# Semaphore bookkeeping of the per-round `Round` class, with its `finished` and `gather` helpers

A Trainium2 kernel in raw Bass, reviewed for correctness before it was run.

## The reference

~~~python
import numpy as np
import jax
import jax.numpy as jnp
def _softmax(x, axis=-1):
    return jax.nn.softmax(x, axis=axis)
def _gelu(x):
    return jax.nn.gelu(x, approximate=True)
def _silu(x):
    return jax.nn.silu(x)
def _sigmoid(x):
    return jax.nn.sigmoid(x)
def _layernorm(x, axis=-1, eps=1e-05):
    m = jnp.mean(x, axis=axis, keepdims=True)
    v = jnp.var(x, axis=axis, keepdims=True)
    return (x - m) / jnp.sqrt(v + eps)
def _scatter_add(tgt, idx, src, axis=0):
    return tgt.at[idx].add(src)
def _segment_sum(src, seg, n):
    return jax.ops.segment_sum(src, seg, n)
kernel_name = 'mk_gnn_resnorm_d4_gnn_r64_a06242'
def setup_inputs(seed: int=0):
    np.random.seed(seed)
    _w = jnp.asarray
    def _rec_inputs():
        import jax
        import jax.numpy as jnp
        _gk = jax.random.key(seed)
        x = -0.0001006 + 1 * jax.random.normal(jax.random.fold_in(_gk, 1), (100000, 96), jnp.float32)
        src = jax.random.randint(jax.random.fold_in(_gk, 2), (25000,), 0, 100000, jnp.int32)
        dst = jax.random.randint(jax.random.fold_in(_gk, 3), (25000,), 0, 100000, jnp.int32)
        _o = jnp.argsort(dst, stable=True)
        src = src[_o]
        dst = dst[_o]
        return (x, src, dst)
    x, src, dst = _rec_inputs()
    def _L0_gnn_setup():
        import jax, jax.numpy as jnp
        import numpy as np
        N_NODES = 50000
        N_EDGES = 12500
        D_IN = 96
        D_OUT = 96
        K_HOPS = 4
        key = jax.random.key(seed)
        k1, k2, k3, k4, k5 = jax.random.split(key, 5)
        x = jax.random.normal(k1, (N_NODES, D_IN), dtype=jnp.float32)
        row = jax.random.randint(k2, (N_EDGES,), 0, N_NODES)
        col = jax.random.randint(k3, (N_EDGES,), 0, N_NODES)
        edge_index = jnp.stack([row, col], axis=0).astype(jnp.int64)
        bound = 1.0 / np.sqrt(K_HOPS * D_IN)
        weight = jax.random.uniform(k4, (K_HOPS, D_IN, D_OUT), dtype=jnp.float32, minval=-bound, maxval=bound)
        bias = jax.random.uniform(k5, (D_OUT,), dtype=jnp.float32, minval=-bound, maxval=bound)
        return {'x': x, 'edge_index': edge_index, 'weight': weight, 'bias': bias}
    _L0_gnn_all = _L0_gnn_setup()
    _L0_gnn_in = {k: v for k, v in _L0_gnn_all.items() if k in ('weight', 'bias')}
    del _L0_gnn_all
    def _L1_gnn_setup():
        import jax, jax.numpy as jnp
        import numpy as np
        N_NODES = 50000
        N_EDGES = 12500
        D = 96
        DEPTH = 2
        key = jax.random.key(seed)
        ks = jax.random.split(key, 8)
        scale = 1.0 / np.sqrt(D)
        x = jax.random.normal(ks[0], (N_NODES, D), dtype=jnp.float32)
        W0 = jax.random.normal(ks[1], (DEPTH, D, D), dtype=jnp.float32) * scale
        b0 = jnp.zeros((DEPTH, D), dtype=jnp.float32)
        W1 = jax.random.normal(ks[2], (DEPTH, D, D), dtype=jnp.float32) * scale
        b1 = jnp.zeros((DEPTH, D), dtype=jnp.float32)
        W2 = jax.random.normal(ks[3], (DEPTH, 2 * D, D), dtype=jnp.float32) * (1.0 / np.sqrt(2 * D))
        b2 = jnp.zeros((DEPTH, D), dtype=jnp.float32)
        edge_src = jax.random.randint(ks[4], (N_EDGES,), 0, N_NODES, dtype=jnp.int64 if jax.config.jax_enable_x64 else jnp.int32)
        edge_dst = jnp.sort(jax.random.randint(ks[5], (N_EDGES,), 0, N_NODES, dtype=jnp.int64 if jax.config.jax_enable_x64 else jnp.int32))
        return {'x': x, 'W0': W0, 'b0': b0, 'W1': W1, 'b1': b1, 'W2': W2, 'b2': b2, 'edge_src': edge_src, 'edge_dst': edge_dst}
    _L1_gnn_all = _L1_gnn_setup()
    _L1_gnn_in = {k: v for k, v in _L1_gnn_all.items() if k in ('W0', 'b0', 'W1', 'b1', 'W2', 'b2')}
    del _L1_gnn_all
    def _L2_gnn_setup():
        import jax, jax.numpy as jnp
        import numpy as np
        N_NODES = 50000
        N_EDGES = 12500
        D_IN = 96
        D_OUT = 96
        key = jax.random.key(seed)
        k1, k2, k3, k4 = jax.random.split(key, 4)
        x = jax.random.normal(k1, (N_NODES, D_IN), dtype=jnp.float32)
        edge_index = jax.random.randint(k2, (2, N_EDGES), 0, N_NODES, dtype=jnp.int64)
        W = jax.random.normal(k3, (D_IN, D_OUT), dtype=jnp.float32) * (1.0 / np.sqrt(D_IN))
        b = jax.random.normal(k4, (D_OUT,), dtype=jnp.float32) * 0.01
        return {'x': x, 'edge_index': edge_index, 'W': W, 'b': b}
    _L2_gnn_all = _L2_gnn_setup()
    _L2_gnn_in = {k: v for k, v in _L2_gnn_all.items() if k in ('W', 'b')}
    del _L2_gnn_all
    def _L3_gnn_setup():
        import jax, jax.numpy as jnp
        import numpy as np
        EPS = 1e-07
        BETA = 1.0
        key = jax.random.key(seed)
        k1, k2, k3, k4 = jax.random.split(key, 4)
        N, E, D_IN, D_OUT = (50000, 12500, 96, 96)
        feat = jax.random.normal(k1, (N, D_IN), dtype=jnp.float32)
        src = jax.random.randint(k2, (E,), 0, N, dtype=jnp.int32)
        dst = jax.random.randint(k3, (E,), 0, N, dtype=jnp.int32)
        W = jax.random.normal(k4, (D_IN, D_OUT), dtype=jnp.float32) / np.sqrt(D_IN)
        b = jnp.zeros((D_OUT,), dtype=jnp.float32)
        return {'feat': feat, 'src': src, 'dst': dst, 'W': W, 'b': b}
    _L3_gnn_all = _L3_gnn_setup()
    _L3_gnn_in = {k: v for k, v in _L3_gnn_all.items() if k in ('W', 'b')}
    del _L3_gnn_all
    return {'x': x, 'src': src, 'dst': dst, 'L0_gnn_weight': _L0_gnn_in['weight'], 'L0_gnn_bias': _L0_gnn_in['bias'], 'L1_gnn_W0': _L1_gnn_in['W0'], 'L1_gnn_b0': _L1_gnn_in['b0'], 'L1_gnn_W1': _L1_gnn_in['W1'], 'L1_gnn_b1': _L1_gnn_in['b1'], 'L1_gnn_W2': _L1_gnn_in['W2'], 'L1_gnn_b2': _L1_gnn_in['b2'], 'L2_gnn_W': _L2_gnn_in['W'], 'L2_gnn_b': _L2_gnn_in['b'], 'L3_gnn_W': _L3_gnn_in['W'], 'L3_gnn_b': _L3_gnn_in['b']}
def reference(x, src, dst, L0_gnn_weight, L0_gnn_bias, L1_gnn_W0, L1_gnn_b0, L1_gnn_W1, L1_gnn_b1, L1_gnn_W2, L1_gnn_b2, L2_gnn_W, L2_gnn_b, L3_gnn_W, L3_gnn_b):
    import jax
    import jax.numpy as jnp
    def _L0_gnn_ref(x, edge_index, weight, bias):
        import jax, jax.numpy as jnp
        import numpy as np
        N_NODES = 50000
        N_EDGES = 12500
        D_IN = 96
        D_OUT = 96
        K_HOPS = 4
        row, col = (edge_index[0], edge_index[1])
        n = x.shape[0]
        ew = jnp.ones((row.shape[0],), dtype=x.dtype)
        deg = jax.ops.segment_sum(ew, row, num_segments=n)
        dinv = jnp.where(deg > 0, jax.lax.rsqrt(jnp.maximum(deg, 1e-12)), 0.0)
        norm = -dinv[row] * ew * dinv[col]
        def prop(h):
            return jax.ops.segment_sum(norm[:, None] * h[col], row, num_segments=n)
        k_hops = weight.shape[0]
        tx0 = x
        out = tx0 @ weight[0]
        tx1 = prop(x)
        out = out + tx1 @ weight[1]
        for k in range(2, k_hops):
            tx2 = 2.0 * prop(tx1) - tx0
            out = out + tx2 @ weight[k]
            tx0, tx1 = (tx1, tx2)
        return out + bias
    def _L1_gnn_ref(x, W0, b0, W1, b1, W2, b2, edge_src, edge_dst):
        import jax, jax.numpy as jnp
        import numpy as np
        N_NODES = 50000
        N_EDGES = 12500
        D = 96
        DEPTH = 2
        n = x.shape[0]
        depth = W0.shape[0]
        for i in range(depth):
            h_self = x @ W1[i] + b1[i]
            h_nb = x @ W0[i] + b0[i]
            agg = jax.ops.segment_sum(h_nb[edge_src], edge_dst, num_segments=n)
            x = jnp.concatenate([h_self, agg], axis=-1) @ W2[i] + b2[i]
            x = x / jnp.std(x, axis=-1, ddof=1, keepdims=True)
        return x
    def _L2_gnn_ref(x, edge_index, W, b):
        import jax, jax.numpy as jnp
        import numpy as np
        N_NODES = 50000
        N_EDGES = 12500
        D_IN = 96
        D_OUT = 96
        num_nodes = x.shape[0]
        src, dst = (edge_index[0], edge_index[1])
        messages = x[src] @ W + b
        out = jax.ops.segment_sum(messages, dst, num_segments=num_nodes)
        deg = jax.ops.segment_sum(jnp.ones((dst.shape[0],), dtype=x.dtype), dst, num_segments=num_nodes)
        deg = jnp.clip(deg, 1.0, None)
        return out / deg[:, None]
    def _L3_gnn_ref(feat, src, dst, W, b):
        import jax, jax.numpy as jnp
        import numpy as np
        EPS = 1e-07
        BETA = 1.0
        N = feat.shape[0]
        m = jax.nn.relu(feat[src]) + EPS
        logits = BETA * m
        seg_max = jax.ops.segment_max(logits, dst, num_segments=N)
        ex = jnp.exp(logits - seg_max[dst])
        denom = jax.ops.segment_sum(ex, dst, num_segments=N)
        a = ex / denom[dst]
        msg = jax.ops.segment_sum(a * m, dst, num_segments=N)
        feats = feat + msg
        return feats @ W + b
    edge_index = jnp.stack([src, dst])
    x = _layernorm(x + _L0_gnn_ref(x, edge_index, L0_gnn_weight, L0_gnn_bias), axis=-1)
    x = _layernorm(x + _L1_gnn_ref(x, L1_gnn_W0, L1_gnn_b0, L1_gnn_W1, L1_gnn_b1, L1_gnn_W2, L1_gnn_b2, src, dst), axis=-1)
    x = _layernorm(x + _L2_gnn_ref(x, edge_index, L2_gnn_W, L2_gnn_b), axis=-1)
    x = _layernorm(x + _L3_gnn_ref(x, src, dst, L3_gnn_W, L3_gnn_b), axis=-1)
    return x
_drawn_inputs = setup_inputs
def setup_inputs(seed=0):
    import zlib
    import numpy as np
    out = dict(_drawn_inputs(seed))
    spreads = {'L1_gnn_b0': (0.0, 0.327),
     'L1_gnn_b1': (0.0, 0.1),
     'L1_gnn_b2': (0.0, 0.1),
     'L3_gnn_b': (0.0, 0.1)}
    factors = {'L2_gnn_b': 8.0}
    for name, (base, spread) in spreads.items():
        noise = np.random.default_rng([zlib.crc32(name.encode()), seed]).standard_normal(out[name].shape)
        drawn = base * np.exp(spread * noise) if base else spread * noise
        out[name] = jnp.asarray(drawn.astype(out[name].dtype))
    for name, factor in factors.items():
        out[name] = (out[name] * factor).astype(out[name].dtype)
    return out
~~~

## The kernel before

This version passed the check below.

Parts that the change does not touch are left out, as marked.

~~~python
import numpy as np
import concourse.bass as bass
from concourse import mybir
from contextlib import ExitStack
F32 = mybir.dt.float32
I32 = mybir.dt.int32
ALU = mybir.AluOpType
ACT = mybir.ActivationFunctionType
AX = mybir.AxisListType
P = 128
N, D, E = 100000, 96, 25000
D1 = D + 1
SORT = 32768
SORT_BITS = 15
SORT_COLS = SORT // P
TILES = -(-E // P)
EP = TILES * P
W = 7
GROUPS = TILES // W
PAIRS = GROUPS // 2
GE = W * P
NONE_ROW = EP
FAR = float(1 << 20)
DP, DT = 125, 8
DROWS = DP * DT
CREDIT = 16
LN_EPS = 1e-5
MSG_EPS = 1e-7
class Steps:
    def __init__(self, sem, start, names, unit=1):
        self.sem, self.start, self.names, self.unit = sem, start, names, unit
        self.n = 0
    def at(self, i, name, back=0):
        k = self.start + (self.names.index(name) + 1 - back * len(self.names)) * self.unit
        return i * (len(self.names) * self.unit) + k
    def done(self, instruction, name):
        assert self.names[self.n % len(self.names)] == name, (name, self.names[self.n % len(self.names)])
        self.n += 1
        return instruction.then_inc(self.sem, self.unit)
    def end(self, rounds):
        return self.start + rounds * len(self.names) * self.unit
def weave(*programs):
    programs = list(programs)
# ... lines 44 to 49 left out
def gnn_program(nc, x, src, dst, cheb_w, cheb_b, sage_w0, sage_b0, sage_w1, sage_b1, sage_w2, sage_b2,
                mean_w, mean_b, soft_w, soft_b, out):
    ctx = ExitStack()
    with ctx:
        def sb(name, shape, dt=F32):
            return ctx.enter_context(nc.sbuf_tensor(name, shape, dt))
        def sem(name):
            return ctx.enter_context(nc.semaphore(name))
        def dram(name, shape):
            return nc.dram_tensor(name, shape, F32, kind="Internal").ap()
# ... lines 60 to 65 left out
        agg_d = [dram(f"agg_table{k}", [EP + 1, D]) for k in range(3)]
        r_d = [dram(f"src_rows{k}", [GROUPS, P, W * D]) for k in range(3)]
        t_d = [dram(f"dst_rows{k}", [GROUPS, P, W * D]) for k in range(4)]
        ident = sb("ident", [P, P])
        zrow = sb("zrow", [1, D])
# ... lines 71 to 99 left out
        DS = 4
# ... lines 101 to 112 left out
        GB = pair("GB", [P, W, D])
        RB = pair("RB", [P, W, D1])
        TB = pair("TB", [P, W, D])
        TH = pair("TH", [P, W, D])
        RH = pair("RH", [P, W, D1])
        AR = pair("AR", [P, W, D])
        OR = pair("OR", [P, W, D])
# ... lines 120 to 124 left out
        FL = pair("FL", [D1, GE])
        SC = pair("SC", [D1, GE])
        XT = [sb(f"XT{k}", [D1, GE]) for k in range(2)]
        MX = pair("MX", [P, GE + 1])
        DEN = pair("DEN", [P, GE])
        NUM = pair("NUM", [P, GE])
        MB = sb("MB", [P, GE])
        DEC = sb("DEC", [P, GE])
        EX = sb("EX", [P, GE])
        QQ = sb("QQ", [P, GE])
        MS = sb("MS", [P, GE])
        K = [DEN[0][:, 0:512], NUM[0][:, 0:512]]
        V = [DEN[1][:, 0:512], NUM[1][:, 0:512]]
        MASK = [MB[:, 0:512], DEC[:, 0:512]]
        DIF = EX[:, 0:512]
        KPREV, KNEXT, LOCAL, CPROD, CONT = QQ[:, 0:512], MS[:, 0:512], MX[0][:, 0:512], MX[1][:, 0:512], EX[:, 0:512]
        SIDX, CNT = MB[:, 0:512], DEC[:, 0:512]
        fill = TH[0][0:DP, :, :].rearrange("p w d -> p (w d)")[:, 0:320]
        PS = [ctx.enter_context(nc.psum_tensor(f"PS{k}", [P, 1024], F32)) for k in range(4)]
# ... lines 144 to 146 left out
        loaded_e = sem("loaded_e")
        pool_init = sem("pool_init")
        filled = sem("filled")
        prep_v = sem("prep_v")
        prep_pe = sem("prep_pe")
        sort_step = sem("sort_step")
        switch_ready = sem("switch_ready")
        switched = sem("switched")
        v_back = sem("v_back")
        keys_out = sem("keys_out")
        keys_in = sem("keys_in")
        post_pe = sem("post_pe")
        idx_ready = sem("idx_ready")
        map_out = sem("map_out")
        d1_ld = [Steps(sem(f"dense_loaded{s}"), 0, ["x"], 16) for s in range(DS)]
        d1_st = [Steps(sem(f"dense_stored{s}"), CREDIT, ["x1"], 16) for s in range(DS)]
        d1_pe = [Steps(sem(f"dense_pe{s}"), CREDIT, ["xT", "mm"]) for s in range(DS)]
        d1_act = [Steps(sem(f"dense_act{s}"), CREDIT, ["xT", "sq", "sd"]) for s in range(DS)]
        d1_v = [Steps(sem(f"dense_v{s}"), CREDIT, ["sum", "r", "x1"]) for s in range(DS)]
        D1N = N // DROWS // DS
        D2S = 2
        D2N = N // DROWS // D2S
        d2_ld = [Steps(d1_ld[s].sem, d1_ld[s].end(D1N), ["x1"], 16) for s in range(D2S)]
        d2_st = [Steps(d1_st[s].sem, d1_st[s].end(D1N), ["out"], 16) for s in range(D2S)]
        d2_pe = [Steps(d1_pe[s].sem, d1_pe[s].end(D1N), ["x1T", "mm0", "h1T", "mm1", "x3T", "mm3"]) for s in range(D2S)]
        d2_act = [Steps(d1_act[s].sem, d1_act[s].end(D1N), ["x1T", "sd1", "h1T", "sq2", "sd2", "sqz", "sdz", "x3T", "sqo", "sdo"]) for s in range(D2S)]
        d2_v = [Steps(d1_v[s].sem, d1_v[s].end(D1N),
                      ["bn", "dm", "dm2", "m2", "m2s", "r1", "h1", "sum2", "r2", "h2", "z",
                       "sumz", "rz", "x3", "sumo", "ro", "out"]) for s in range(D2S)]
        x_v = x.rearrange("(g p i) d -> g p (i d)", p=DP, i=DT)
        x1_v = x1_d.rearrange("(g p i) d -> g p (i d)", p=DP, i=DT)
        out_v = out.rearrange("(g p i) d -> g p (i d)", p=DP, i=DT)
        def group(view, g):
            v = view[bass.ds(g, 1)]
            return v.rearrange("g p f -> (g p) f")
        def by8(t):
            return t[:, :].rearrange("p (t d) -> p t d", d=D)
        def spread(scale, tiles, p=P):
            return scale.unsqueeze(2).to_broadcast([p, tiles, D])
        dma_sems = {k: [sem(f"{k}_dma{b}") for b in range(2)] for k in ("ga", "gb", "fl", "ld", "st", "sc")}
        step_sems = {k: sem(f"{k}_steps") for k in ("idx", "sidx", "rpe", "ract", "rv", "tpe", "tact", "tv")}
        pool_dmas = ("ga", "gb", "sc")
        reached = {k: 0 if k in pool_dmas else CREDIT for k in (*dma_sems, *step_sems)}
        class Round:
            def __init__(self, **lists):
                for k in step_sems:
                    made = Steps(step_sems[k], reached[k], lists.get(k, []))
                    reached[k] = made.end(GROUPS)
                    vars(self)[k] = made
                for k in dma_sems:
                    unit = 16 * (lists.get(k, 0))
                    made = [Steps(q, reached[k], ["all"] if unit else [], unit) for q in dma_sems[k]]
                    reached[k] = made[0].end(PAIRS)
                    vars(self)[k] = made
        map_put = [Round(idx=["a", "row"], sc=W) for side in range(2)]
        map_get = [Round(idx=["a"], ga=W), Round(idx=["a"], gb=W)]
        BN = ["bn", "dm", "dm2", "m2", "m2s", "r"]
        cheb = [
            Round(idx=["a"], ga=W, fl=1, st=2, rpe=["zT", "back"], rv=["scaled", "scan", "u"]),
            Round(idx=["a"], ga=W, fl=1, st=2, rpe=["zT", "back"], rv=["scan", "u"]),
            Round(idx=["a", "b"], sidx=["s"], ga=W, gb=W, fl=1, ld=2, sc=W, rpe=["zT", "mix", "xT", "self"],
                  ract=["xT", "sq", "sd"], rv=["scan", "y", "pre", "sum", "r", "x1"]),
        ]
        sage1 = Round(idx=["a", "b"], ga=W, gb=W, fl=1, st=4, rpe=["rT", "agg"], ract=["agg"], rv=["scan"],
                      tpe=["tT", "self"], tact=["tT", "sd"], tv=["h", *BN, "h1"])
        sage2 = Round(idx=["a"], ga=W, fl=1, ld=3, st=3, rpe=["rT", "self", "h1T", "agg"], ract=["rT", "sd", "agg"],
                      rv=["h", *BN, "h1", "scan"], tpe=["tT", "self"], tact=["tT", "sq", "sd", "sqz", "sdz"],
                      tv=["h", "sum", "r", "h2", "z", "sumz", "rz", "x2"])
        meanr = Round(idx=["a"], ga=W, fl=1, ld=3, st=3, rpe=["rT", "self", "x2T", "agg"], ract=["rT", "sq", "sd", "sqz", "sdz"],
                      rv=["h", "sum", "r", "h2", "z", "sumz", "rz", "x2", "scan", "agg"],
                      tact=["sqz", "sdz"], tv=["z", "sumz", "rz", "x3"])
        softr = Round(idx=["a"], sidx=["s"], ga=W, fl=1, ld=2, sc=W, rpe=["x3T"], ract=["sqz", "sdz", "dec", "ex"],
                      rv=["z", "sumz", "rz", "x3", "m", "carry", "max", "kept", "less", "off", "dec", "q",
                          "den", "num", "rec", "msg"],
                      tpe=["tT", "out"], tact=["tT", "sqo", "sdo"], tv=["sumo", "ro", "out"])
        x_v = x.rearrange("(g p i) d -> g p (i d)", p=DP, i=DT)
        x1_v = x1_d.rearrange("(g p i) d -> g p (i d)", p=DP, i=DT)
        out_v = out.rearrange("(g p i) d -> g p (i d)", p=DP, i=DT)
        def group(view, g):
            return view[bass.ds(g, 1)].rearrange("g p f -> (g p) f")
        def table_group(table, g):
            v = table[0:EP].rearrange("(g i p) d -> g p i d", p=P, i=W)
            return v[bass.ds(g, 1)].rearrange("g p i d -> (g p) i d")
        def by_tile(t):
            return t[:, :].rearrange("p (t d) -> p t d", d=D)
        def spread(scale, p, tiles):
            return scale.unsqueeze(2).to_broadcast([p, tiles, D])
        def on(eng, steps, i, name, back=0):
            eng.wait_ge(steps.sem, steps.at(i, name, back))
        def all_on(eng, steps, i, back=0):
            eng.wait_ge(steps.sem, steps.at(i, steps.names[-1], back))
        def finished(eng, r):
            for k in step_sems:
                if vars(r)[k].names:
                    eng.wait_ge(step_sems[k], vars(r)[k].end(GROUPS))
            for k in dma_sems:
                for q in vars(r)[k]:
                    if q.names:
                        eng.wait_ge(q.sem, q.end(PAIRS))
        found_ready = sem("found_ready")
        MAP_Q = 160
        FILLS = 5 + 2 * (N // DP // MAP_Q) + 4
        SORTED = SORT_BITS * (SORT_BITS + 1) // 2 % 2
        POOL_INITS = 9
        WEIGHT_LOADS = 8 + 6
        post_v = sem("post_v")
        roots = sem("roots")
        held = sem("held")
        block = ctx.enter_context(nc.Block())
        @block.sync
        def _(sp):
            for q in (*dma_sems["fl"], *dma_sems["ld"], *dma_sems["st"], *(r.sem for r in d1_st)):
                sp.sem_inc(q, CREDIT)
            sp.wait_ge(pool_init, 2)
            full, rest = E // P, E % P
            for side, (k, v) in enumerate(((src, dst), (dst, src))):
                for t, a in ((key_i, k), (pay_i, v)):
                    rows = a[0:full * P].rearrange("(r p) -> r p", p=P)
                    sp.dma_start(t[:, side, 0:P], rows[0:P, :]).then_inc(loaded_e, 16)
                    sp.dma_start(t[0:full - P, side, P:2 * P], rows[P:full, :]).then_inc(loaded_e, 16)
                    sp.dma_start(t[full - P:full - P + 1, side, P:P + rest],
                                 a[full * P:E].rearrange("(o p) -> o p", o=1)).then_inc(loaded_e, 16)
            for t, a in ((chebw, cheb_w.rearrange("k i o -> i k o")),
                         (w1b1[0:D], sage_w1.rearrange("k i o -> i k o")),
                         (w0b0[0:D], sage_w0.rearrange("k i o -> i k o")),
                         (w2top, sage_w2[:, 0:D, :].rearrange("k i o -> i k o")),
                         (w2bot, sage_w2[:, D:2 * D, :].rearrange("k i o -> i k o"))):
                sp.dma_start(t[:], a).then_inc(loaded_w, 16)
            for t, a in ((w1b1, sage_b1), (w0b0, sage_b0), (b2row, sage_b2)):
                sp.dma_start(t[D:D1], a.rearrange("(o k) f -> o k f", o=1)).then_inc(loaded_w, 16)
            sp.wait_ge(pool_init, 3)
            for n, w, b in ((MEANW, mean_w, mean_b), (SOFTI, soft_w, soft_b), (SOFTW, soft_w, None), (A0, None, cheb_b)):
                if w is not None:
                    sp.dma_start(wt[0:D, n, :], w).then_inc(loaded_w, 16)
                if b is not None:
                    sp.dma_start(wt[D:D1, n, :], b.rearrange("(o f) -> o f", o=1)).then_inc(loaded_w, 16)
            sp.wait_ge(pool_init, 6)
            for table in (*u_d, *agg_d):
                sp.dma_start(table[NONE_ROW:NONE_ROW + 1, :], zrow[:]).then_inc(filled, 16)
            for m in map_d:
                mv = m.rearrange("(c p q) t -> c p (q t)", p=DP, q=MAP_Q)
                for c in range(mv.shape[0]):
# ... lines 289 to 323 left out
            def flags(r, side, g, b, reader, name, i):
                if i is not None:
                    on(sp, reader, g, name, back=2)
                sp.dma_start(FL[b][:], cont_d[side:side + 1, bass.ds(g * GE, GE)].to_broadcast([D1, GE])).then_inc(r.fl[b].sem, 16)
            def rounds(load, store):
                load(0, 0, None)
                load(1, 1, None)
                with sp.Fori(0, PAIRS - 1) as i:
                    for b in range(2):
                        store(i * 2 + b, b, i)
                        load(i * 2 + (b + 2), b, i)
                for b in range(2):
                    store(GROUPS - 2 + b, b, PAIRS - 1)
            for k, r in enumerate(cheb[:2]):
                def load(g, b, i, r=r):
                    flags(r, 0, g, b, r.rv, "scan", i)
                def store(g, b, i, r=r, k=k):
                    on(sp, r.rv, g, "scan")
                    sp.dma_start(sT_d[k][:, bass.ds(g * GE, GE)], SC[b][0:D, :]).then_inc(r.st[b].sem, 16)
                    on(sp, r.rv, g, "u")
                    sp.dma_start(table_group(u_d[k], g), OR[b][:]).then_inc(r.st[b].sem, 16)
                rounds(load, store)
                finished(sp, r)
            r = cheb[2]
            def load(g, b, i, r=r):
# ... lines 349 to 351 left out
                for k, t in enumerate((DEN, NUM)):
                    sp.dma_start(t[b][0:D, :], sT_d[k][:, bass.ds(g * GE, GE)]).then_inc(r.ld[b].sem, 16)
            rounds(load, lambda g, b, i: None)
            finished(sp, r)
# ... lines 356 to 373 left out
            def store(g, b, i, r=r):
                sp.wait_ge(r.ga[b].sem, r.ga[b].at(i, "all"))
                sp.dma_start(group(r_d[0], g), RB[b][:, :, 0:D]).then_inc(r.st[b].sem, 16)
                sp.wait_ge(r.gb[b].sem, r.gb[b].at(i, "all"))
                sp.dma_start(group(t_d[0], g), TB[b][:]).then_inc(r.st[b].sem, 16)
                on(sp, r.ract, g, "agg")
                sp.dma_start(table_group(agg_d[0], g), AR[b][:]).then_inc(r.st[b].sem, 16)
                on(sp, r.tv, g, "h1")
                sp.dma_start(group(t_d[1], g), TH[b][:]).then_inc(r.st[b].sem, 16)
            rounds(load, store)
            finished(sp, sage1)
            r = sage2
            def load(g, b, i, r=r):
                flags(r, 1, g, b, r.rv, "scan", i)
                if i is not None:
                    on(sp, r.rpe, g, "rT", back=2)
                sp.dma_start(RB[b][:, :, 0:D], group(r_d[0], g)).then_inc(r.ld[b].sem, 16)
                if i is not None:
                    on(sp, r.tv, g, "z", back=2)
                sp.dma_start(TB[b][:], group(t_d[0], g)).then_inc(r.ld[b].sem, 16)
                if i is not None:
                    on(sp, r.tpe, g, "tT", back=2)
                sp.dma_start(TH[b][:], group(t_d[1], g)).then_inc(r.ld[b].sem, 16)
            def store(g, b, i, r=r):
                on(sp, r.rv, g, "h1")
                sp.dma_start(group(r_d[1], g), RH[b][:, :, 0:D]).then_inc(r.st[b].sem, 16)
                on(sp, r.ract, g, "agg")
                sp.dma_start(table_group(agg_d[1], g), AR[b][:]).then_inc(r.st[b].sem, 16)
                on(sp, r.tv, g, "x2")
                sp.dma_start(group(t_d[2], g), OR[b][:]).then_inc(r.st[b].sem, 16)
            rounds(load, store)
            finished(sp, sage2)
            r = meanr
            def load(g, b, i, r=r):
                flags(r, 1, g, b, r.rv, "scan", i)
                if i is not None:
                    on(sp, r.rv, g, "z", back=2)
                sp.dma_start(RB[b][:, :, 0:D], group(r_d[0], g)).then_inc(r.ld[b].sem, 16)
                if i is not None:
                    on(sp, r.rpe, g, "x2T", back=2)
                    sp.wait_ge(r.st[b].sem, r.st[b].at(i, "all"))
                sp.dma_start(RH[b][:, :, 0:D], group(r_d[1], g)).then_inc(r.ld[b].sem, 16)
                if i is not None:
                    on(sp, r.tv, g, "z", back=2)
                sp.dma_start(TB[b][:], group(t_d[2], g)).then_inc(r.ld[b].sem, 16)
            def store(g, b, i, r=r):
                on(sp, r.rv, g, "x2")
                sp.dma_start(group(r_d[2], g), RH[b][:, :, 0:D]).then_inc(r.st[b].sem, 16)
                on(sp, r.rv, g, "agg")
                sp.dma_start(table_group(agg_d[2], g), AR[b][:]).then_inc(r.st[b].sem, 16)
                on(sp, r.tv, g, "x3")
                sp.dma_start(group(t_d[3], g), OR[b][:]).then_inc(r.st[b].sem, 16)
            rounds(load, store)
            finished(sp, meanr)
            r = softr
            def load(g, b, i, r=r):
                flags(r, 1, g, b, r.rv, "num", i)
                if i is not None:
                    on(sp, r.rv, g, "z", back=2)
                sp.dma_start(RB[b][:, :, 0:D], group(r_d[2], g)).then_inc(r.ld[b].sem, 16)
                if i is not None:
                    on(sp, r.tpe, g, "tT", back=2)
                sp.dma_start(TB[b][:], group(t_d[3], g)).then_inc(r.ld[b].sem, 16)
            rounds(load, lambda g, b, i: None)
            for b in range(2):
                sp.wait_ge(r.sc[b].sem, r.sc[b].end(PAIRS))
        @block.gpsimd
        def _(gp):
            gp.sem_inc(step_sems["idx"], CREDIT)
            gp.sem_inc(step_sems["sidx"], CREDIT)
            gp.memset(key_i[:], N).then_inc(pool_init, 1)
            gp.memset(pay_i[:], 0).then_inc(pool_init, 1)
# ... lines 446 to 457 left out
            def hold(*conditions):
                for steps, i, name, back in conditions:
                    on(gp, steps, i, name, back)
                gp.sem_inc(held, 1)
            def cols(t, side, g):
                return t[:, side, bass.ds(g * W, W)]
            def copy_idx(steps, name, to, columns, dmas, i, b, first=False):
                if not first:
                    on(gp, dmas[b], i, "all", back=1)
                steps.done(gp.tensor_copy(to[b][:], columns), name)
            gp.wait_ge(idx_ready, 1)
            gp.wait_ge(filled, 16 * FILLS)
            def put_map(r, side, i, first=False):
                for b in range(2):
                    g = i * 2 + b
                    copy_idx(r.idx, "a", idx_a, cols(scat_i, side, g), r.sc, i, b, first)
                    r.idx.done(gp.tensor_copy(mrow[b][:], mapv[:, side, bass.ds(g * W, W), :]), "row")
                    hold((r.idx, g, "row", 0))
                    for w in range(W):
                        gp.indirect_dma_start(
                            out=map_d[side], out_offset=bass.IndirectOffsetOnAxis(ap=idx_a[b][:, w:w + 1], axis=0),
                            in_=mrow[b][:, w, :], in_offset=None, bounds_check=last_node, oob_is_err=False,
                        ).then_inc(r.sc[b].sem, 16)
            put_map(map_put[0], 0, 0, first=True)
            for side, r in enumerate(map_put):
                with gp.Fori(1 - side, PAIRS) as i:
                    put_map(r, side, i)
            finished(gp, map_put[1])
            for side, r in enumerate(map_get):
                dmas = (r.ga, r.gb)[side]
                def fetch(i, b, side=side, r=r, dmas=dmas):
                    g = i * 2 + b
                    r.idx.done(gp.tensor_copy(idx_a[b][:], cols(pay_i, side, g)), "a")
                    hold((r.idx, g, "a", 0))
                    for w in range(W):
                        gp.indirect_dma_start(
                            out=mrow[b][:, w, :], out_offset=None, in_=map_d[side],
                            in_offset=bass.IndirectOffsetOnAxis(ap=idx_a[b][:, w:w + 1], axis=0),
                        ).then_inc(dmas[b].sem, 16)
                def keep(i, b, side=side, dmas=dmas):
                    on(gp, dmas[b], i, "all")
                    gp.tensor_copy(found[:, side, bass.ds((i * 2 + b) * W, W), :], mrow[b][:]).then_inc(map_out, 1)
                for b in range(2):
                    if side:
                        gp.wait_ge(map_out, GROUPS)
                    fetch(0, b)
                with gp.Fori(0, PAIRS - 1) as i:
                    for b in range(2):
                        keep(i, b)
                        gp.wait_ge(map_out, i * 2 + (b + 1 + side * GROUPS))
                        fetch(i + 1, b)
                for b in range(2):
                    keep(PAIRS - 1, b)
            def gather(r, key, b, to, table, idx):
                for w in range(W):
                    gp.indirect_dma_start(out=to[b][:, w, 0:D], out_offset=None, in_=table,
                                          in_offset=bass.IndirectOffsetOnAxis(ap=idx[b][:, w:w + 1], axis=0),
                                          ).then_inc(vars(r)[key][b].sem, 16)
            def scatter(r, b, table, rows, idx):
                for w in range(W):
                    gp.indirect_dma_start(out=table, out_offset=bass.IndirectOffsetOnAxis(ap=idx[b][:, w:w + 1], axis=0),
                                          in_=rows[b][:, w, :], in_offset=None, bounds_check=last_node, oob_is_err=False,
                                          ).then_inc(r.sc[b].sem, 16)
            found_rows = lambda side, g: found_i[:, side, bass.ds(g * W, W)]
            gp.wait_ge(found_ready, 1)
            for k, r in enumerate(cheb[:2]):
                with gp.Fori(0, PAIRS) as i:
                    for b in range(2):
                        g = i * 2 + b
                        copy_idx(r.idx, "a", idx_a, cols(pay_i, 0, g) if k == 0 else found_rows(0, g), r.ga, i, b)
                        hold((r.rpe, g, "zT", 2), (r.idx, g, "a", 0))
                        gather(r, "ga", b, GB, x if k == 0 else u_d[k - 1], idx_a)
                finished(gp, r)
            for s in range(DS):
                gp.wait_ge(d1_st[s].sem, d1_st[s].end(D1N))
            r = cheb[2]
            def fetch3(i, b):
                g = i * 2 + b
                copy_idx(r.idx, "a", idx_a, found_rows(0, g), r.ga, i, b)
                copy_idx(r.idx, "b", idx_b, cols(key_i, 0, g), r.gb, i, b)
                hold((r.rpe, g, "zT", 2), (r.idx, g, "b", 0))
                gather(r, "ga", b, GB, u_d[1], idx_a)
                hold((r.rpe, g, "xT", 2))
                gather(r, "gb", b, RB, x, idx_b)
            def put(r, i, b, side, steps, name, table):
                g = i * 2 + b
                copy_idx(r.sidx, "s", idx_s, cols(scat_i, side, g), r.sc, i, b)
                hold((steps, g, name, 0), (r.sidx, g, "s", 0))
                scatter(r, b, table, OR, idx_s)
            def lagging(fetch, put_):
                fetch(0, 0)
                fetch(0, 1)
                put_(0, 0)
                with gp.Fori(1, PAIRS) as i:
                    fetch(i, 0)
                    put_(i - 1, 1)
                    fetch(i, 1)
                    put_(i, 0)
                put_(PAIRS - 1, 1)
            lagging(fetch3, lambda i, b: put(r, i, b, 0, r.rv, "x1", x1_d))
            finished(gp, r)
            r = sage1
            with gp.Fori(0, PAIRS) as i:
                for b in range(2):
                    g = i * 2 + b
                    copy_idx(r.idx, "a", idx_a, cols(pay_i, 1, g), r.ga, i, b)
                    copy_idx(r.idx, "b", idx_b, cols(key_i, 1, g), r.gb, i, b)
                    hold((r.rpe, g, "rT", 2), (r.st[b], i, "all", 1), (r.idx, g, "b", 0))
                    gather(r, "ga", b, RB, x1_d, idx_a)
                    hold((r.tpe, g, "tT", 2))
                    gather(r, "gb", b, TB, x1_d, idx_b)
            finished(gp, r)
            for r, table in ((sage2, agg_d[0]), (meanr, agg_d[1])):
                with gp.Fori(0, PAIRS) as i:
                    for b in range(2):
                        g = i * 2 + b
                        copy_idx(r.idx, "a", idx_a, found_rows(1, g), r.ga, i, b)
                        hold((r.rv, g, "h", 2), (r.idx, g, "a", 0))
                        gather(r, "ga", b, GB, table, idx_a)
                finished(gp, r)
            r = softr
            for s in range(D2S):
                gp.wait_ge(d2_st[s].sem, d2_st[s].end(D2N))
            def fetch4(i, b):
                g = i * 2 + b
                copy_idx(r.idx, "a", idx_a, found_rows(1, g), r.ga, i, b)
                hold((r.rv, g, "z", 2), (r.idx, g, "a", 0))
                gather(r, "ga", b, GB, agg_d[2], idx_a)
            lagging(fetch4, lambda i, b: put(r, i, b, 1, r.tv, "out", out))
        def sort_plan():
            for k in range(1, SORT_BITS + 1):
                if k <= 6:
                    yield ("flip", k - 1 if k > 1 else None, k)
                else:
                    if k == 7:
                        yield ("flip", 6, None)
                    yield ("switch",)
                    yield ("flip", k - 8 if k > 7 else None, k - 7 if k < SORT_BITS else None)
                    for j in range(k - 8, -1, -1):
                        yield ("step", 1 << j)
# ... lines 598 to 603 left out
        def _(pe):
            for s in range(DS):
                pe.sem_inc(d1_pe[s].sem, CREDIT)
            pe.sem_inc(step_sems["rpe"], CREDIT)
            pe.sem_inc(step_sems["tpe"], CREDIT)
            pe.wait_ge(pool_init, POOL_INITS)
            pe.wait_ge(loaded_w, 16 * WEIGHT_LOADS)
# ... lines 611 to 673 left out
            for s in range(DS):
                pe.wait_ge(d1_v[s].sem, d1_v[s].end(D1N))
            for k, r in enumerate(cheb):
                def chain(g, b, i, k=k, r=r):
                    if k == 0:
                        on(pe, r.rv, g, "scaled")
                    else:
                        on(pe, r.ga[b], i, "all")
                    on(pe, r.rv, g, r.rv.names[-1], back=1)
                    r.rpe.done(transposed(PS[b], tile(GB[b])), "zT")
                    on(pe, r.rv, g, "scan")
                    if k < 2:
                        r.rpe.done(transposed_back(PS[2 + b], SC[b]), "back")
                        return
                    on(pe, r.ld[b], i, "all")
                    r.rpe.done(times(PS[2 + b], [(tile_T(DEN[b], D), w96(B1)), (tile_T(NUM[b], D), w96(B2)),
                                                 (tile_T(SC[b], D), w96(B3))]), "mix")
                    on(pe, r.gb[b], i, "all")
                    r.rpe.done(transposed(PS[b], tile(RB[b])), "xT")
                    on(pe, r.ract, g, "xT")
                    on(pe, r.rv, g, "y")
                    r.rpe.done(times(PS[2 + b], [(tile_T(XT[0]), w97(A0))]), "self")
                def transposed_back(ps, t):
                    for i in range(W):
                        last = pe.transpose(ps[:, i * P:i * P + D], t[0:D, i * P:(i + 1) * P], ident[0:D, 0:D])
                    return last
                with pe.Fori(0, PAIRS) as i:
                    for b in range(2):
                        chain(i * 2 + b, b, i)
# ... lines 703 to 725 left out
            def src1(r, g, b, i):
                on(pe, r.ga[b], i, "all")
                on(pe, r.ract, g, "agg", back=1)
                r.rpe.done(transposed(PS[0], tile(RB[b], D1), width=D1), "rT")
# ... lines 730 to 732 left out
            def dst1(r, g, b, i):
                on(pe, r.gb[b], i, "all")
                on(pe, r.tv, g, r.tv.names[-1], back=1)
                r.tpe.done(transposed(PS[1], tile(TB[b])), "tT")
                yield
                on(pe, r.tact, g, "tT")
                r.tpe.done(times(PS[1], [(tile_T(XT[1]), w97(SELF0))]), "self")
            def src2(r, g, b, i):
                on(pe, r.ld[b], i, "all")
                on(pe, r.ract, g, "agg", back=1)
                r.rpe.done(transposed(PS[0], tile(RB[b])), "rT")
# ... lines 744 to 752 left out
            def dst2(r, g, b, i):
                on(pe, r.ld[b], i, "all")
                on(pe, r.tv, g, "h2", back=1)
                r.tpe.done(transposed(PS[1], tile(TH[b])), "tT")
                yield
                on(pe, r.tact, g, "tT")
                r.tpe.done(times(PS[1], [(tile_T(XT[1]), w97(SELF1))]), "self")
            def src3(r, g, b, i):
                on(pe, r.ld[b], i, "all")
                on(pe, r.rv, g, "agg", back=1)
                r.rpe.done(transposed(PS[0], tile(RH[b])), "rT")
# ... lines 764 to 777 left out
            def dst4(r, g, b, i):
                on(pe, r.ld[b], i, "all")
                on(pe, r.tv, g, "out", back=1)
                r.tpe.done(transposed(PS[1], tile(TB[b])), "tT")
                yield
                on(pe, r.tact, g, "tT")
                on(pe, r.rv, g, "msg")
                r.tpe.done(times(PS[1], [(tile_T(XT[1]), w97(SOFTI)), (tile_T(MS, D), w96(SOFTW))]), "out")
            for r, streams in ((sage1, (src1, dst1)), (sage2, (src2, dst2)), (meanr, (src3,)), (softr, (src4, dst4))):
                with pe.Fori(0, PAIRS) as i:
                    for b in range(2):
                        weave(*(stream(r, i * 2 + b, b, i) for stream in streams))
                finished(pe, r)
        @block.scalar
        def _(act):
            for s in range(DS):
                act.sem_inc(d1_act[s].sem, CREDIT)
            act.sem_inc(step_sems["ract"], CREDIT)
            act.sem_inc(step_sems["tact"], CREDIT)
            cur = n = 0
            for op in sort_plan():
# ... lines 799 to 808 left out
            LN = float(D) ** -0.5
            STD = float(D - 1) ** -0.5
# ... lines 811 to 834 left out
            r = cheb[2]
            with act.Fori(0, PAIRS) as i:
                for b in range(2):
                    g = i * 2 + b
# ... lines 839 to 847 left out
            def d2(i, s):
                ps, pe_, v = PS[2 + s], d2_pe[s], d2_v[s]
                Z = dH[s + 2]
# ... lines 851 to 882 left out
            def src1(r, g, b, i):
                on(act, r.rpe, g, "agg")
                on(act, r.st[b], i, "all", back=1)
                on(act, r.tv, g, "h", back=2)
                r.ract.done(act.copy(AR[b][:], rows_of(PS[0], P, W)), "agg")
                yield
            def dst_T(r, g, last):
                on(act, r.tpe, g, "tT")
                on(act, r.tpe, g, last, back=1)
                r.tact.done(act.copy(XT[1][0:D, :], PS[1][0:D, 0:GE]), "tT")
# ... lines 893 to 980 left out
        def _(dve):
# ... lines 982 to 1075 left out
            KS = K[cur]
# ... lines 1077 to 1144 left out
            with dve.Fori(0, D1N) as i:
                weave(*(d1(i, s) for s in range(DS)))
            dve.wait_ge(map_out, 2 * GROUPS)
            a = do(dve.tensor_copy(found_i[:], found[:, :, :, 0]))
            need(a)
            dve.sem_inc(found_ready, 1)
            def cols(t, g):
                return t[:, bass.ds(g * W, W)]
            def scan(out, flags_, values, before, op1=ALU.add):
                return dve.tensor_tensor_scan(out, flags_, values, before, ALU.mult, op1)
            def sums(r, g, b, i, rows, source):
# ... lines 1156 to 1204 left out
            def d2(i, s):
                v, a_, m, ps = d2_v[s], d2_act[s], dsm[s], PS[2 + s]
                rows = rows_of(ps, DP, DT)
                H, Z, X, OUT, SQ = (by_tile(t) for t in (dH[s], dH[s + 2], dX[s], dX[s + 2], dSQ[s]))
# ... lines 1209 to 1386 left out
_INS = ["x", "src", "dst", "L0_gnn_weight", "L0_gnn_bias", "L1_gnn_W0", "L1_gnn_b0", "L1_gnn_W1", "L1_gnn_b1",
        "L1_gnn_W2", "L1_gnn_b2", "L2_gnn_W", "L2_gnn_b", "L3_gnn_W", "L3_gnn_b"]
def kernel(**inputs):
# ... lines 1390 to 1393 left out
    for name in _INS:
        a = np.ascontiguousarray(inputs[name])
        arrays[f"in_{name}"] = a
        args.append(nc.dram_tensor(f"in_{name}", a.shape, mybir.dt.from_np(a.dtype), kind="ExternalInput").ap())
    args.append(nc.dram_tensor("out_x", (N, D), F32, kind="ExternalOutput").ap())
# ... lines 1399 to 1402 left out
~~~

## The change

The change makes the progress counters of each round explicit. `Round` keeps its engine-step counters in `self.steps` and its DMA counters in `self.dmas`, and then names every counter as an ordinary attribute instead of writing through `vars(self)`. `finished` walks the two dictionaries, and `gather` looks its counter up in `r.dmas[key]`. The schedule, the semaphore values and the instruction stream are meant to stay the same.

~~~diff
--- before.py
+++ after.py
@@ -188,17 +188,20 @@
         pool_dmas = ("ga", "gb", "sc")
         reached = {k: 0 if k in pool_dmas else CREDIT for k in (*dma_sems, *step_sems)}
         class Round:
             def __init__(self, **lists):
+                self.steps, self.dmas = {}, {}
                 for k in step_sems:
-                    made = Steps(step_sems[k], reached[k], lists.get(k, []))
-                    reached[k] = made.end(GROUPS)
-                    vars(self)[k] = made
+                    self.steps[k] = Steps(step_sems[k], reached[k], lists.get(k, []))
+                    reached[k] = self.steps[k].end(GROUPS)
                 for k in dma_sems:
                     unit = 16 * (lists.get(k, 0))
-                    made = [Steps(q, reached[k], ["all"] if unit else [], unit) for q in dma_sems[k]]
-                    reached[k] = made[0].end(PAIRS)
-                    vars(self)[k] = made
+                    self.dmas[k] = [Steps(q, reached[k], ["all"] if unit else [], unit) for q in dma_sems[k]]
+                    reached[k] = self.dmas[k][0].end(PAIRS)
+                self.idx, self.sidx, self.rpe, self.ract = (self.steps[k] for k in ("idx", "sidx", "rpe", "ract"))
+                self.rv, self.tpe, self.tact, self.tv = (self.steps[k] for k in ("rv", "tpe", "tact", "tv"))
+                self.ga, self.gb, self.sc = (self.dmas[k] for k in ("ga", "gb", "sc"))
+                self.fl, self.ld, self.st = (self.dmas[k] for k in ("fl", "ld", "st"))
         map_put = [Round(idx=["a", "row"], sc=W) for side in range(2)]
         map_get = [Round(idx=["a"], ga=W), Round(idx=["a"], gb=W)]
         BN = ["bn", "dm", "dm2", "m2", "m2s", "r"]
         cheb = [
@@ -235,13 +238,13 @@
             eng.wait_ge(steps.sem, steps.at(i, name, back))
         def all_on(eng, steps, i, back=0):
             eng.wait_ge(steps.sem, steps.at(i, steps.names[-1], back))
         def finished(eng, r):
-            for k in step_sems:
-                if vars(r)[k].names:
-                    eng.wait_ge(step_sems[k], vars(r)[k].end(GROUPS))
-            for k in dma_sems:
-                for q in vars(r)[k]:
+            for steps in r.steps.values():
+                if steps.names:
+                    eng.wait_ge(steps.sem, steps.end(GROUPS))
+            for made in r.dmas.values():
+                for q in made:
                     if q.names:
                         eng.wait_ge(q.sem, q.end(PAIRS))
         found_ready = sem("found_ready")
         MAP_Q = 160
@@ -511,9 +514,9 @@
             def gather(r, key, b, to, table, idx):
                 for w in range(W):
                     gp.indirect_dma_start(out=to[b][:, w, 0:D], out_offset=None, in_=table,
                                           in_offset=bass.IndirectOffsetOnAxis(ap=idx[b][:, w:w + 1], axis=0),
-                                          ).then_inc(vars(r)[key][b].sem, 16)
+                                          ).then_inc(r.dmas[key][b].sem, 16)
             def scatter(r, b, table, rows, idx):
                 for w in range(W):
                     gp.indirect_dma_start(out=table, out_offset=bass.IndirectOffsetOnAxis(ap=idx[b][:, w:w + 1], axis=0),
                                           in_=rows[b][:, w, :], in_offset=None, bounds_check=last_node, oob_is_err=False,
~~~

## The check

The check is the build for the chip, then a run in the instruction-level simulator with its race detector on. The run must end, and the outputs must be finite and agree with the reference within bounds. The ways it can end:

A. it passes
B. a data race: two accesses to the same memory (SBUF, PSUM or DRAM) that nothing orders, a PSUM bank conflict among them
C. a semaphore race: a wait that different increments can meet, or an increment or clear that is not ordered with a wait and can change what the wait sees
D. deadlock or hang: instructions wait on each other for ever, whether the build finds the cycle, the simulator stops, or the run times out
E. NaN or inf turns up in an output or on the way
F. wrong values: finite, but they differ from the reference by more than the check allows
G. a read of memory that was never written or still holds another tile's data, or an access out of bounds
H. the build refuses the kernel: no space, an operand or instruction that the hardware rules do not allow, or a check of the builder such as low-precision accumulation
I. the chip stops the program with an error

## The review, before the run

The edit touches only Python that runs while the program is built. The question is whether any emitted wait, increment or address differs from the version that passed.

**Attributes.** `step_sems` has eight keys: idx, sidx, rpe, ract, rv, tpe, tact, tv. The two unpacking lines name exactly those eight, four and four, with targets and key strings in the same order. `dma_sems` has six keys: ga, gb, fl, ld, st, sc. The unpackings name ga, gb, sc and then fl, ld, st, again in matching order. A swap here, such as `fl` with `ld`, would send waits to the wrong semaphore. There is none.

**Object identity.** `Steps.done` keeps the count `self.n` and asserts the name order. `self.idx` and `self.steps["idx"]` are the same object, and `self.ga` is the same list as `self.dmas["ga"]`. No counter is duplicated, so the assertion sees the same sequence.

**Running totals.** `reached[k] = self.steps[k].end(GROUPS)` and `reached[k] = self.dmas[k][0].end(PAIRS)` use the same expressions as before, after construction. With TILES = 196, GROUPS = 28 and PAIRS = 14:
- idx starts at 16. The two `map_put` rounds bring it to 72 and 128, and the two `map_get` rounds to 156 and 184. The three `cheb` rounds bring it to 212, 240 and 296.
- ga starts at 0, with unit 16·7 = 112. The first `map_get` round ends it at 1568, which is the start of `cheb[0]`. Fourteen trips of seven gathers at 16 each give another 1568 per buffer.
- rv runs 16, 100, 156, 324 over the three `cheb` rounds.

A missing list gives `[]` for steps and unit 0 for DMAs, so an idle round leaves the total alone, as before.

**Early waits.** For `hold((r.rpe, g, "zT", 2), ...)` at g = 0 in `cheb[0]`, the value is 16 + 1 − 4 = 13, below the 16 credit. For sage1, `on(act, r.tv, g, "h", back=2)` gives 16 + 1 − 16 = 1. Both are met at once on the first trip, and neither changed.

**`finished`.** It used to wait on `step_sems[k]`. It now waits on `steps.sem`, which the constructor received as `step_sems[k]`. Dictionary insertion order keeps the wait order. The `if steps.names` and `if q.names` guards remain, so idle semaphores are still skipped. The step waits use GROUPS and the DMA waits use PAIRS, as before.

**`gather`.** `r.dmas[key][b].sem` is the same semaphore as `vars(r)[key][b].sem` for both keys passed, `"ga"` and `"gb"`. Each indirect DMA still adds 16, and the seven of one group still make one "all" step of 112.

**Python scoping.** The generator expressions inside `__init__` close over `self`, a function local, so they resolve. The names `step_sems`, `dma_sems` and `reached` come from the enclosing function, as before. The loop variable `steps` in `finished` shadows nothing it needs. The attribute `steps` does not collide with any key.

**Buffers and numerics.** GB, RB, TB, OR, the PSUM tensors, the DRAM tables, the shapes and all arithmetic are untouched. The orders that guarded their reuse, for example `copy_idx(r.idx, "a", idx_a, ..., r.ga, i, b)` with its `back=1` wait, resolve to the same numbers.

**Least trusted place.** Code in the omitted regions might still read a round through `vars(r)`. A lookup by key would still work, because the attributes are set on the instance. Only iteration over all of `vars(r)` would now meet the two extra entries `steps` and `dmas`. Both loops over counters in the visible code are in `finished`, which iterates the new dictionaries directly.

Every suspicion ends in an identical emitted program.

Chances: A 97%, B 0.5%, C 0.5%, D 0.7%, E 0.1%, F 0.3%, G 0.2%, H 0.6%, I 0.1%.

Forecast: A

## The result

The version passed the check.

## Which parts matter

Each of these was run through the same check:

- the change without its part at lines 239 to 243 (from `for k in step_sems:`) of the kernel before: passed the check
- the change without its part at lines 515 to 515 (from `).then_inc(vars(r)[key][b].sem, 16)`) of the kernel before: passed the check

## Why

The change alters only Python objects that hold counters while the program is built. It holds because each name still resolves to a `Steps` object with the same semaphore, start, names and unit.

**Unpacking.** The riskiest lines are the four that name the attributes, such as `self.rv, self.tpe, self.tact, self.tv = (self.steps[k] for k in ("rv", "tpe", "tact", "tv"))`. Targets and strings stand in the same order on all four, and together they cover the eight keys of `step_sems` and the six of `dma_sems`. If `fl` and `ld` had been swapped, `flags` would increment the `ld` semaphore in `cheb[0]`. The wait that reads the flags is not printed; if it goes through `on` with "all", `names.index` would raise while building, because `ld` has no names in that round. If the build got past that, `finished`, reading the dictionary, would wait for `fl` to reach 16 + 14·16 = 240 while it stood at 16, and never go on. If `rv` and `tv` had been swapped, `r.rv` in a `cheb` round would hold an empty name list, and `names.index("scan")` would raise while building. Both slips: not run.

**Running totals.** TILES is 196, so GROUPS is 28 and PAIRS is 14. `reached[k] = self.steps[k].end(GROUPS)` and `reached[k] = self.dmas[k][0].end(PAIRS)` keep the former expressions.
- `idx` goes 16, 72, 128, 156, 184, so `cheb[0]` starts at 184.
- `ga` reaches 14·112 = 1568 in the first `map_get` round, and `cheb[0]` starts there.

Without the update of `reached` for steps, `cheb[0]` would wait on `idx` from 16, a value passed long before. A gather could then read `idx_a` before its copy. With GROUPS in place of PAIRS for the DMAs, later starts would be too high and their waits would not be met. Both slips: not run.

**`finished`.** `eng.wait_ge(steps.sem, steps.end(GROUPS))` uses the semaphore the constructor received as `step_sems[k]`. Steps still count groups, and DMAs still count pairs per buffer. Insertion order keeps the waits in their old order, though the order of these waits in `finished`, which must all be met, does not affect the outcome here. The run that kept the old text from `for k in step_sems:` passed. That shows `vars(r)[k]` still finds every counter by key beside the two new entries.

**`gather`.** `r.dmas[key][b].sem` is the semaphore that `vars(r)[key][b].sem` names, because `self.ga` and `self.gb` are the dictionary's own lists. The calls shown pass only `"ga"` and `"gb"`. Seven increments of 16 still make one step of 112. The run that kept `).then_inc(vars(r)[key][b].sem, 16)` passed as well.

The two runs show that neither helper edit is needed for the pass. Both keep the rewritten `Round`, so the class was never tested apart. Leaving it out would remove `r.steps` and `r.dmas`, which the new helpers read; not run.

**What the evidence does not settle.** The emitted programs were not compared instruction by instruction. Regions left out could in principle iterate over all of `vars(r)`; the pass makes a harmful use there unlikely but does not show the lines.

## On a chip

No chip run is shown, and by the code this change should alter no wait or increment, so what was open for the earlier version stays open. The Trainium skill's page "DMA: Bandwidth & Descriptors" warns that partial counts on a semaphore shared by DMAs in flight prove nothing; here the code waits for the whole 112 of one buffer's group before `copy_idx` lets that buffer be gathered again. The same page says that a scatter's indices must be unique within one DMA, and the lines that build `scat_i` are not printed.

## The review in hindsight

The forecast was right. The deciding step was matching the fourteen keys against the unpacking targets, then carrying `reached` forward with numbers through `idx`, `ga` and `rv`, which count out correctly.

The place it trusted least, remaining reads through `vars(r)`, was answered correctly: "A lookup by key would still work, because the attributes are set on the instance." The two runs that put such lookups back both passed.

Two remarks are weaker than they sound. Object identity was offered as protection for the assertion in `done`. In the lines printed, `done` is reached only through the attributes and no wait reads `self.n`, so a second equal `Steps` object in the dictionary would have given the same waits. "Every suspicion ends in an identical emitted program" is an inference from the code; no run compares the programs.

## What to carry to other kernels

When semaphore bookkeeping is refactored, match every unpacked name with its key string, and carry the running start values through several rounds with real numbers. Check that the constructor and the final wait use the same round count for each kind of counter, here groups for steps and pairs for DMAs. When attributes and dictionaries hold the same objects, lookup by name through `vars` still works, as the two partial runs show, while code that iterates over every attribute deserves a search.
